# A change to a kernel

A Trainium2 kernel in raw Bass. Each change is traced through the code before it is run; then its result is given, and at the end why.

## The inputs

From the reference program:

~~~python
kernel_name = 'mk_macaron_d1_jaxref_r8_8198d4'
~~~

The reference program's inputs, by name, type and shape:

~~~text
L0_attn_x: float32 [2, 1024, 256]
L0_attn_Wq: float32 [256, 256]
L0_attn_bq: float32 [256]
L0_attn_Wk: float32 [256, 64]
L0_attn_bk: float32 [64]
L0_attn_Wv: float32 [256, 64]
L0_attn_bv: float32 [64]
L0_attn_Wo: float32 [256, 256]
L0_attn_bo: float32 [256]
L0_ffn_w_gate: float32 [256, 1024]
L0_ffn_w_up: float32 [256, 1024]
L0_ffn_w_down: float32 [1024, 256]
~~~

## The kernel

This version passes the check below. Parts that the changes do not touch are left out, as marked.

~~~python
import concourse.bass as bass
from concourse import mybir
from collections import namedtuple
from contextlib import ExitStack
F32 = mybir.dt.float32
F32R = mybir.dt.float32r
BF16 = mybir.dt.bfloat16
ALU = mybir.AluOpType
ACT = mybir.ActivationFunctionType
P = 128
EPS = 1e-5
ROPE_BASE = 10000.0
# ... lines 13 to 23 left out
def run(nc, ctx, *phases):
    block = ctx.enter_context(nc.Block())
    @block.tensor
    def _(pe):
# ... lines 28 to 30 left out
    def _(act):
# ... lines 32 to 34 left out
    def _(dve):
# ... lines 36 to 38 left out
    def _(pool):
# ... lines 40 to 42 left out
    def _(sp):
# ... lines 44 to 47 left out
        self.nc, self.at = nc, at
# ... lines 49 to 54 left out
        at = self.at
# ... lines 56 to 64 left out
def banks(nc, groups):
    with ExitStack() as listed:
        return [[listed.enter_context(nc.psum_tensor(name, shape, F32)) for name, shape in group] for group in groups]
class NormedChunks:
    def __init__(self, nc, ctx, tag, x, ident, N, keep_all=False, region=None, xt_ps=None):
        self.keep_all = keep_all
        _, self.TILES, self.C = x.shape
        self.x, self.ident, self.N = x, ident, N
        self.TPC = N // P
        self.KT = self.C // P
        TPC, C, KT = self.TPC, self.C, self.KT
        def sb(name, shape, dt):
            if region is not None:
                return region.take(f"{tag}_{name}", shape, dt)
            return ctx.enter_context(nc.sbuf_tensor(f"{tag}_{name}", shape, dt))
        def sem(name):
            return ctx.enter_context(nc.semaphore(f"{tag}_{name}"))
# ... lines 82 to 90 left out
        self.xt_ps = xt_ps if xt_ps is not None else ctx.enter_context(nc.psum_tensor(f"{tag}_xt_ps", [P, KT, N], F32))
# ... lines 92 to 101 left out
    def kept(self, c, t, tiles=1):
# ... lines 103 to 105 left out
    def statistics(self, dve, c):
# ... lines 107 to 110 left out
        for t in range(self.TPC):
            wait_apart(dve, self.stats_step, c * self.TPC + t + 1, self.passed)
            last = dve.bn_aggr(self.mean_var[:, self.kept(c, t), :].rearrange("p a c -> p (a c)"),
                               self.stats[:, t, :])
        last.then_inc(self.stats_ready, 1)
# ... lines 116 to 119 left out
        tiles = self.kept(c, 0, self.TPC)
# ... lines 121 to 129 left out
    def transpose(self, pe, c):
        for t in range(self.TPC):
            pe.wait_ge(self.xn_ready, c * self.TPC + t + 1)
            for k in range(self.KT):
                last = pe.transpose(self.xt_ps[:, k, t * P:(t + 1) * P], self.xn[:, t, k * P:(k + 1) * P],
                                    self.ident[:])
        last.then_inc(self.xt_done, 1)
# ... lines 137 to 149 left out
    def products(self, pe, c, k, weights, banks, first_use):
        for n, (w_part, xt, ready) in enumerate(((0, self.xt_hi, self.hi_ready), (1, self.xt_hi, None),
# ... lines 152 to 154 left out
            for w, bank in zip(weights, banks):
                last = pe.matmul(bank, w[w_part], xt[:, k, :], start=(k == 0 and n == 0), stop=(k == self.KT - 1 and n == 2))
        return last
XLoads = namedtuple("XLoads", "pieces ident_ready ident_bf raw")
class WeightLoads:
    def __init__(self, nc, ctx, tag, loads):
        self.loads = loads
        self.loaded = [ctx.enter_context(nc.semaphore(f"{tag}_loaded{n}")) for n in range(len(loads))]
        self.hi_ready = ctx.enter_context(nc.semaphore(f"{tag}_w_hi_ready"))
        self.ready = ctx.enter_context(nc.semaphore(f"{tag}_w_ready"))
    def high_parts(self, act, n):
        _, _, read, hi, _ = self.loads[n]
        act.wait_ge(self.loaded[n], 16)
        act.activation(hi, read, ACT.Copy).then_inc(self.hi_ready, 1)
    def low_parts(self, dve, n):
        _, _, read, hi, lo = self.loads[n]
        dve.wait_ge(self.hi_ready, n + 1)
        dve.tensor_tensor(lo, read, hi.bitcast(F32), ALU.subtract).then_inc(self.ready, 1)
    def load(self, sp, n):
        dram, tile, *_ = self.loads[n]
        sp.dma_start(tile, dram).then_inc(self.loaded[n], 16)
Tiles = namedtuple("Tiles", "normed region gu y_ps")
Joined = namedtuple("Joined", "take_bank y_free project fill tiles_ready")
Follower = namedtuple("Follower", "high_weights low_weights first_units second_chunk second_tiles")
def ffn_programs(nc, ctx, tag, x, weights, tiles, first_loads=None, out_rows=None, joined=None, follower=None):
    _, TILES, C = x.shape
    KT = C // P
    wg, wu, wd = weights
    BLKS = wd[0].shape[1]
    J = 4
    N = 512
# ... lines 186 to 189 left out
    TPH = TPC // HALVES
    LAST = (CHUNKS * BLKS - 1) * J
    assert BLKS == 2 and CHUNKS >= 3
    def sb(name, shape, dt):
        return tiles.region.take(f"{tag}_{name}", shape, dt)
    def sem(name):
        return ctx.enter_context(nc.semaphore(f"{tag}_{name}"))
    normed, gu, y_ps = tiles.normed, tiles.gu, tiles.y_ps
# ... lines 198 to 228 left out
    def tensor(pe):
        def gate_up(c, blk, j, first):
# ... lines 231 to 235 left out
            if blk == BLKS - 1 and j == J - 1:
                for k in range(KT):
                    last = normed.products(pe, c, k, [[part[:, k, blk, j, :] for part in w] for w in (wg, wu)],
                                           [ps[:] for ps in gu[i]], first_use=False)
                    if k == 0:
                        last.then_inc(normed.xt_used, 1)
                last.then_inc(up_done, 1)
            else:
                for w, ps in zip((wg, wu), gu[i]):
                    for k in range(KT):
                        last = normed.products(pe, c, k, [[part[:, k, blk, j, :] for part in w]], [ps[:]],
                                               first_use=(blk == 0 and j == 0 and w is wg))
                    last.then_inc(gate_done if w is wg else up_done, 1)
        def down_tile(blk, j, t):
            rows = slice(t * P, (t + 1) * P)
            for m, (hp, wp) in enumerate(((hs_hi, wd[0]), (hs_hi, wd[1]), (hs_lo, wd[0]))):
                last = pe.matmul(y_ps[:, t, :], hp[:, blk, j, rows], wp[:, blk, j, :],
# ... lines 253 to 255 left out
            return last
        def down(c, blk, j):
# ... lines 258 to 264 left out
            for t in range(TPC):
                last = down_tile(blk, j, t)
            if j == J - 1:
                last.then_inc(hs_free, 1)
# ... lines 269 to 315 left out
    def scalar(act):
# ... lines 317 to 321 left out
        def last_high_part(half, j):
            act.wait_ge(hs_ready, LAST + half * J + j + 1)
            cols = slice(half * TPH * P, (half + 1) * TPH * P)
            act.activation(hs_hi[:, BLKS - 1, j, cols], hs[:, j, cols], ACT.Copy).then_inc(hi_ready, 1)
        def stage(c, blk, hidden=True, sparse=True, more=True):
            for j in range(J):
# ... lines 328 to 334 left out
                elif hidden:
# ... lines 336 to 372 left out
    def vector(dve):
# ... lines 374 to 411 left out
        def last_keep(half, j):
            op, bound = (ALU.is_le, 0.0) if j % 2 else (ALU.is_ge, 1.0)
            dve.wait_ge(dve_step, (CHUNKS * BLKS - 1) * SPARSIFY_STEPS + 7 + j)
            cols = slice(half * TPH * P, (half + 1) * TPH * P)
            dve.scalar_tensor_tensor(out=hs[:, j, cols], in0=rank[:, j, cols], scalar=bound, in1=h[:, BLKS - 1, j, cols],
                                     op0=op, op1=ALU.mult).then_inc(hs_ready, 1)
        def last_low_part(half, j):
            dve.wait_ge(hi_ready, LAST + half * J + j + 1)
            cols = slice(half * TPH * P, (half + 1) * TPH * P)
            dve.tensor_tensor(hs_lo[:, BLKS - 1, j, cols], hs[:, j, cols], hs_hi[:, BLKS - 1, j, cols].bitcast(F32),
# ... lines 422 to 497 left out
    def gpsimd(pool):
# ... lines 499 to 506 left out
        if first_loads:
            make_identity(pool, normed.ident, x_loads.ident_ready)
            pool.wait_ge(x_loads.ident_ready, 2)
            pool.tensor_copy(x_loads.ident_bf[:], normed.ident[:]).then_inc(x_loads.ident_ready, 1)
# ... lines 511 to 538 left out
def qkv_programs(nc, ctx, x, normed, FIRST, w_raw, raw_loaded, bias_cols, bv_row, cos_t, sin_t, q_rows, k_rows, v, group_rows, region, qk_ps, hooks):
    N = 512
# ... lines 541 to 544 left out
    _, KVH, _, HD = v.shape
    KV = KVH * HD
    def sb(name, shape, dt):
        return region.take(f"qkv_{name}", shape, dt)
    def sem(name):
        return ctx.enter_context(nc.semaphore(f"qkv_{name}"))
    TPC, KT = normed.TPC, normed.KT
# ... lines 552 to 554 left out
    T = group_rows.T
    cos = sb("cos", [P, T], F32)
    sin = sb("sin", [P, T], F32)
# ... lines 558 to 563 left out
    DIFFERENCES = group_rows.DIFFERENCES
    assert 2 * N == T and 2 * KV == P and 2 * DIFFERENCES == N
    def has_differences(c, u):
        return u == QM and c % 2 == 0
    def key_columns(c):
        start = c * N // T * group_rows.K_COLUMNS
        return bass.ds(start + c * N % T, N), bass.ds(start + T, DIFFERENCES)
# ... lines 571 to 586 left out
    stored = group_rows.stored
    def unit(pe, c, u, more=True):
# ... lines 589 to 594 left out
        for k in range(KT):
            cols = [slice((2 * u + which) * P, (2 * u + which + 1) * P) for which in range(2)]
            last = normed.products(pe, n, k, [[part[:, k, col] for part in (w_hi, w_lo)] for col in cols],
                                   [ps[:] for ps in qk_ps[u]], first_use=(u == 0))
            if k == 0 and u == UNITS - 1:
                last.then_inc(normed.xt_used, 1)
        last.then_inc(qk_done, 1)
    def values(pe, c):
        col = 2 * UNITS * P
        for t in range(TPC):
            rows = slice(t * P, (t + 1) * P)
            n = 0
            for k in range(KT):
                for ws, xs in ((w_hi, normed.xt_hi), (w_lo, normed.xt_hi), (w_hi, normed.xt_lo)):
                    last = pe.matmul(v_ps[:, t, :], xs[:, k, rows], ws[:, k, col:col + KV],
                                     start=(n == 0 and t == 0), stop=(n == 3 * KT - 1), skip_group_check=True)
                    n += 1
        last.then_inc(v_done, 1)
# ... lines 613 to 635 left out
    FILLS = {(e, UNITS - 1): [(e, h) for h in range(group_rows.QPK)] for e in range(2)}
    def scalar(act):
        def high(c, u):
            n = c * UNITS + u
            act.wait_ge(turned_ready, n + 1)
            act.wait_ge(stored[u][0], 16 * group_rows.stores(u, c))
            act.activation(parts[:, u, 0, :], turned[:, u, :], ACT.Copy).then_inc(hi_ready, 1)
        def chunk(c, last=False):
            for u in range(UNITS):
                turn = u == UNITS - 2 and not last
# ... lines 646 to 649 left out
                for e, h in FILLS.get((c, u), ()):
                    group_rows.fill_q(act, e, h)
# ... lines 652 to 655 left out
        act.wait_ge(group_rows.zero_ready, 1)
        for c in range(0, CHUNKS - 1):
            chunk(c)
        chunk(CHUNKS - 1, last=True)
    def turn(dve, c, u):
# ... lines 661 to 664 left out
        tokens = slice(c * N % T, c * N % T + N)
# ... lines 666 to 670 left out
    def take_values(dve, c):
        dve.wait_ge(v_done, c + 1)
        dve.tensor_tensor(v[:, :, bass.ds(c * TPC, TPC), :], v_ps.rearrange("p t (h d) -> p h t d", d=HD),
                          bv[:].rearrange("p (h d) -> p h d", d=HD)[:, :, None, :].to_broadcast([P, KVH, TPC, HD]),
# ... lines 675 to 699 left out
    def gpsimd(pool):
# ... lines 701 to 708 left out
        def low(c, u):
            pool.wait_ge(hi_ready, c * UNITS + u + 1)
            pool.wait_ge(stored[u][1], 16 * group_rows.stores(u, c))
# ... lines 712 to 719 left out
        pool.memset(group_rows.zero[:], 0.0).then_inc(group_rows.zero_ready, 1)
# ... lines 721 to 725 left out
    def sync(sp):
# ... lines 727 to 744 left out
        FIRST_BATCH = T // N
        for c in range(FIRST_BATCH):
            store(c)
        group_rows.wait_stored(sp, FIRST_BATCH)
        sp.wait_ge(group_rows.filled, 1)
        sp.wait_ge(group_rows.q_filled, group_rows.QPK)
        group_rows.load_m(sp, 0)
        for c in range(FIRST_BATCH, CHUNKS):
            store(c)
            if c == FIRST_BATCH:
                group_rows.copy_s(sp, 0)
                sp.wait_ge(group_rows.filled, 2)
                sp.wait_ge(group_rows.q_filled, 2 * group_rows.QPK)
                group_rows.load_m(sp, 1)
    def banks_free(pe, bank):
        if bank == "m":
# ... lines 761 to 765 left out
class GroupRows:
# ... lines 767 to 770 left out
    DIFFERENCES = 256
    def __init__(self, nc, ctx, region, q_rows, k_rows, T, HD):
        HEADS, KVH = q_rows.shape[0] // HD, k_rows.shape[0] // HD
        self.T, self.KVH, self.QPK, self.ROWS = T, KVH, HEADS // KVH, q_rows.shape[1] * HD
        self.K_COLUMNS = T + self.DIFFERENCES
        self.q_groups = q_rows.rearrange("(g i d) r t -> g (d r) i t", i=self.QPK, d=HD)
        self.k_groups = k_rows.rearrange("(g d) r t -> g (d r) t", d=HD)
        self.s_lane, self.m_lane = slice(0, self.LANE), slice(self.LANE, 2 * self.LANE)
        self.s_rows, self.m_rows = slice(0, self.ROWS), slice(self.LANE, self.LANE + self.ROWS)
        self.at, self.q, self.k = {}, [], []
        for e in range(2):
            self.at[e] = region.at
            self.q.append(region.take(f"q{e}", [P, self.QC, self.QPK, T // self.QC], F32R))
            self.k.append(region.take(f"k{e}", [P, self.K_COLUMNS], F32R))
        self.zero = region.take("zero", [P, 1], F32)
        self.zero_ready = ctx.enter_context(nc.semaphore("zero_ready"))
        self.filled = ctx.enter_context(nc.semaphore("rows_filled"))
        self.q_filled = ctx.enter_context(nc.semaphore("rows_q_filled"))
        self.s_loaded = [ctx.enter_context(nc.semaphore(f"s_loaded{e}")) for e in range(2)]
        self.m_loaded = [ctx.enter_context(nc.semaphore(f"m_loaded{e}")) for e in range(2)]
        self.stored = [[ctx.enter_context(nc.semaphore(f"rows_stored{u}_{part}")) for part in range(2)] for u in range(3)]
# ... lines 792 to 797 left out
    def fill_q(self, act, e, piece):
        qc, first = piece // 2, piece % 2 * self.QPK // 2
        part = self.q[e][:, qc, first:first + self.QPK // 2, :].rearrange("p h t -> p (h t)")
        act.activation(part, self.zero[:].to_broadcast([P, self.T]), ACT.Copy).then_inc(self.q_filled, 1)
    def fill_k(self, pool, e):
        pool.memset(self.k[e][:].bitcast(F32), -1.0).then_inc(self.filled, 1)
    def copy_s(self, sp, g):
        e = g % 2
        sp.wait_ge(self.m_loaded[e], 16 * self.M_LOADS * (g // 2 + 1))
        for tile in (self.q[e][:].rearrange("p q h t -> p (q h t)"), self.k[e][:, :self.T]):
            sp.dma_start(tile[self.s_rows].bitcast(F32), tile[self.m_rows].bitcast(F32)).then_inc(self.s_loaded[e], 16)
    def load_m(self, sp, g):
        e, b, head = g % 2, g // self.KVH, g % self.KVH
        tokens = slice(b * self.T, (b + 1) * self.T)
        for qc in range(self.QC):
            part = slice(tokens.start + qc * self.T // self.QC, tokens.start + (qc + 1) * self.T // self.QC)
            sp.dma_start(self.q[e][self.m_rows, qc].bitcast(F32), self.q_groups[bass.ds(head, 1), :, :, part]
                         .rearrange("g r i t -> r (g i) t")).then_inc(self.m_loaded[e], 16)
        columns = slice(b * self.K_COLUMNS, (b + 1) * self.K_COLUMNS)
        sp.dma_start(self.k[e][self.m_rows].bitcast(F32), self.k_groups[bass.ds(head, 1), :, columns]
                     .rearrange("g r t -> r (g t)")).then_inc(self.m_loaded[e], 16)
class Output:
    def __init__(self, nc, ctx, late, hole, x, wo_rows, den_rows, inverse_rows, KVH, QPK, HD, T, N, y_banks):
        self.hole = hole
        self.x, self.wo_rows, self.KVH, self.QPK, self.HD, self.T, self.N = x, wo_rows, KVH, QPK, HD, T, N
        _, TILES, C = x.shape
        self.KT = C // P
        self.QC = T // N
        self.HEADS = C // HD
        self.PER_K = P // HD
        KT = self.KT
        assert QPK * 32 == P and KT == 2 and TILES * P == 2 * T
        tokens = TILES * P
        def sem(name):
            return ctx.enter_context(nc.semaphore(f"out_{name}"))
        at = late.at
        self.num = late.take("out_num", [P, KT, tokens], F32)
        self.at_lo = late.take("out_at_lo", [P, KT, tokens], F32R, over=at)
        at = late.at
# ... lines 837 to 839 left out
        at = hole.at
# ... lines 841 to 844 left out
        self.den_parts = [hole.take(f"out_den_parts{b}", [P, cols], F32, over=at + 4 * sum(self.den_cols[:b]))
                          for b, cols in enumerate(self.den_cols)]
# ... lines 847 to 851 left out
        self.stored = [[sem(f"stored{e}_{qc}") for qc in range(self.QC)] for e in range(2)]
# ... lines 853 to 874 left out
    def columns(self, b, qc):
        return slice(b * self.T + qc * self.N, b * self.T + (qc + 1) * self.N)
    def den_row(self, b, k, qc):
        return (qc * self.HEADS + k * self.PER_K) if b == 0 else (self.QC * self.HEADS + qc * self.PER_K)
    def store(self, queue, sums, g, qc, numerators=True, denominators=True):
        b, head = g // self.KVH, g % self.KVH * self.QPK
        k, first = head // self.PER_K, head % self.PER_K
        cols, HD, stored = self.columns(b, qc), self.HD, self.stored[g % 2][qc]
        for h in range(self.QPK):
            rows = slice((first + h) * HD, (first + h + 1) * HD)
            if self.direct(g) and denominators:
                queue.dma_start(self.den[rows, k, cols], sums[qc][32 * h + HD:32 * h + 2 * HD]).then_inc(stored, 16)
            if numerators:
                queue.dma_start(self.num[rows, k, cols], sums[qc][32 * h:32 * h + HD]).then_inc(stored, 16)
        if not self.direct(g):
            row = self.den_row(b, k, qc) + first
            queue.dma_start(self.den_rows[row:row + self.QPK], sums[qc][HD:P:32]).then_inc(stored, 16)
# ... lines 892 to 904 left out
    def store_inverse(self, sp, b):
        sp.wait_ge(self.inverted, sum(self.inverse_pieces(n) for n in range(b + 1)))
        columns = self.inverse_rows[:, self.ROW_SPANS[b], :].rearrange("d r (s c) -> (r s) d c", c=self.den_cols[b])
        sp.dma_start(columns, self.den_parts[b][:][:, None, :].to_broadcast([P, self.HD, self.den_cols[b]]))\
# ... lines 909 to 916 left out
    def split(self, pool, n):
# ... lines 918 to 920 left out
        cols = self.columns(b, qc)
        num, hi = self.num[:, k, cols], self.at_hi[:, k, cols]
        pool.tensor_tensor(num, num, self.den[:, k, cols], ALU.mult).then_inc(self.quotient_ready, 1)
# ... lines 924 to 926 left out
        pool.tensor_tensor(self.at_lo[:, k, cols], num, hi.bitcast(F32), ALU.subtract).then_inc(self.lo_ready, 1)
# ... lines 928 to 936 left out
        at = self.columns(1, qc).start + piece * self.PIECE
        part = self.den[:, 1, at:at + self.PIECE]
        dve.reciprocal(part, part).then_inc(self.last_inverted, 1)
    def last_split(self, dve, qc):
        cols = self.columns(1, qc)
        num, hi = self.num[:, 1, cols], self.at_hi[:, 1, cols]
        dve.wait_ge(self.last_inverted, self.PIECES * (qc + 1))
        dve.tensor_tensor(num, num, self.den[:, 1, cols], ALU.mult).then_inc(self.last_quotient, 1)
        dve.wait_ge(self.last_quotient, qc + 1)
        dve.tensor_copy(hi, num).then_inc(self.last_hi_ready, 1)
        dve.wait_ge(self.last_hi_ready, qc + 1)
        dve.tensor_tensor(self.at_lo[:, 1, cols], num, hi.bitcast(F32), ALU.subtract).then_inc(self.last_lo_ready, 1)
    def project(self, pe, pair):
        b, qc = divmod(pair // 2, self.QC)
        if pair == 0:
            pe.wait_ge(self.wo_lo_ready, 1)
        pe.wait_ge(self.lo_ready, len(self.EARLY) if b else self.KT * (qc + 1))
        if b == 1:
            pe.wait_ge(self.last_lo_ready, qc + 1)
        if pair >= 2:
            pe.wait_ge(self.y_added, pair - 1)
        for half in range(2):
            rows = slice((2 * pair + half) * P, (2 * pair + half + 1) * P)
            n = 0
            for k in range(self.KT):
                for at, wo in ((self.at_hi, self.wo[0]), (self.at_hi, self.wo[1]), (self.at_lo, self.wo[0])):
                    last = pe.matmul(self.y_ps[pair % 2][:, half, :], at[:, k, rows], wo[:, k, :],
                                     start=(half == 0 and n == 0), stop=(n == 3 * self.KT - 1), skip_group_check=True)
                    n += 1
        last.then_inc(self.y_done, 1)
    def add(self, dve, pair, x_biased):
        dve.wait_ge(x_biased, 2 * pair + 2)
# ... lines 969 to 975 stand in the diff
    SHIFT = 2
    KVH = v.shape[1]
    B = x.shape[1] * P // T
    GROUPS = B * KVH
    QPK = group_rows.QPK
    KB = T // P
    N = 512
    QC = T // N
    TPC = N // P
    SCALE = 1.0 / float(HD) ** 0.5
    assert QPK == 4 and QC == 2 and GROUPS % 2 == 0 and ROWS + SHIFT <= group_rows.LANE
    S_UNITS = []
    for qc in range(QC):
        full = [(kb, 0, N, 0) for kb in range(TPC * qc)]
        ends = [(TPC * qc + i, i * P, N - i * P, i * P) for i in range(TPC)]
        joined = (ends[3][0], ends[3][1], P, 0)
        S_UNITS += [(qc, [piece]) for piece in full + ends[:1]] + [(qc, [ends[2]]), (qc, [ends[1], joined])]
    SU = len(S_UNITS)
    SPAN = [slice(min(at for *_, at in pieces), N) for _, pieces in S_UNITS]
    MASKS = [[at for kb, _, _, at in pieces if kb >= TPC * qc] for qc, pieces in S_UNITS]
    DIAGONAL = [u for u in range(SU) if MASKS[u]]
    CHUNK_FIRST = [[q for q, _ in S_UNITS].index(qc) for qc in range(QC)]
    CHUNK_LAST = [first - 1 for first in CHUNK_FIRST[1:]] + [SU - 1]
    M_UNITS = [(t, h, kc, min(N, (t + 1) * P - kc * N)) for t in range(KB) for kc in range(t // TPC + 1)
               for h in range(QPK)]
    MU = len(M_UNITS)
    MU_HALF = TPC * QPK
    HALF = group_rows.DIFFERENCES
# ... lines 1004 to 1006 left out
    assert 2 * HALF == N and len(PAIRED) == 2 * PAIRS
    def width(unit):
        return HALF if unit in PAIRED else unit[3]
    def fills(half):
        of = {cols: [unit for unit in half if unit[3] == cols and unit not in PAIRED] for cols in (P, 2 * P, 3 * P, N)}
# ... lines 1012 to 1014 left out
        kinds = [[[unit] for unit in of[N]], [three_one[0], twos[0], *three_one[1:3], twos[1], three_one[3]],
                 [list(pair) for pair in zip(paired[::2], paired[1::2])]]
        count = sum(map(len, kinds))
        shares = [len(kind) / count for kind in kinds]
        for i in range(count):
            left = [k for k in range(len(kinds)) if kinds[k]]
            yield kinds[max(left, key=lambda k: (i + 1) * shares[k] - shares[k] * count + len(kinds[k]))].pop(0)
    M_FILLS = [*fills(M_UNITS[:MU_HALF]), *fills(M_UNITS[MU_HALF:])]
    M_UNITS = [unit for fill in M_FILLS for unit in fill]
    FILL_AT = [i for i, fill in enumerate(M_FILLS) for _ in fill]
    FILL_FIRST = [FILL_AT.index(i) for i in range(len(M_FILLS))]
    FILL_LAST = [first + len(fill) - 1 for first, fill in zip(FILL_FIRST, M_FILLS)]
    COLUMNS = [slice(0, width(unit)) if unit is fill[0] else slice(N - width(unit), N) for fill in M_FILLS for unit in fill]
    PAIR_AT = [m for m in FILL_FIRST if M_UNITS[m] in PAIRED]
    assert len(M_UNITS) == MU and all(sum(map(width, fill)) == N for fill in M_FILLS)
    assert len(PAIR_AT) == PAIRS and all(M_UNITS[m + 1] in PAIRED for m in PAIR_AT)
    AHEAD = 2
    M_BANKS = 3
    S_BANKS = 4
    GAINS = 2
    LAST = GROUPS - 1
    ORDER = ("ssmdsmvmsssmmdsmvssmmsssmsmvtmsdm"
             "msdmsvmsmssmvsmsmsvmssmsmsvsssmms"
             "smsvtmsssmsmvsmssmvmsm")
    FIRST_MAXIMA = MU_HALF
    FIRST_TURNS = (26, 11)
# ... lines 1041 to 1046 stand in the diff
    def steps(g):
        count = dict.fromkeys("smtvd", 0)
        for kind in ORDER:
            n = count[kind]
            count[kind] += 1
            if kind == "s":
                n += (g * SU + AHEAD) * QPK
                if FIRST_HEADS <= n < GROUPS * SU * QPK:
                    yield kind, n
            elif kind == "m":
                fill = FILL_AT[FIRST_MAXIMA] + n
                first = (g + 1 + fill // len(M_FILLS)) * MU
                for m in range(FILL_FIRST[fill % len(M_FILLS)], FILL_LAST[fill % len(M_FILLS)] + 1):
                    if first + m < GROUPS * MU:
                        yield kind, first + m
            elif kind == "v":
                if n + g * SU >= LEAD_IN:
                    yield kind, n + g * SU
            else:
                n += (g + 1) * (QC if kind == "t" else PAIRS)
                if n < GROUPS * (QC if kind == "t" else PAIRS):
                    yield kind, n
    def lead_in():
        heads = 0
        for n in range(MU + FIRST_MAXIMA):
            for turn, after in enumerate((FIRST_TURNS[0], MU + FIRST_TURNS[1])):
                if n == after:
                    yield "t", turn
            for pair, at in enumerate(PAIR_AT):
                if n == FILL_FIRST[FILL_AT[at] - FIRST_GAINS]:
                    yield "d", pair
            yield "m", n
            if (n >= MU or (n >= S_FROM and (n - S_FROM) % 2 == 0)) and heads < FIRST_HEADS:
                yield "s", heads
                heads += 1
    ALL_STEPS = [*lead_in(), *(step for g in range(GROUPS) for step in steps(g))]
    RING = [step for step in ALL_STEPS if step[0] == "t" or (step[0] == "m" and step[1] % MU in FILL_FIRST)]
    RING_BANK = {step: i % M_BANKS for i, step in enumerate(RING)}
    BANK_USER = dict(zip(RING[M_BANKS:], RING))
    def turn_bank(n):
        return RING_BANK["t", n]
    def unit_bank(n):
        return RING_BANK["m", n - n % MU + FILL_FIRST[FILL_AT[n % MU]]]
    def sb(name, shape, dt):
        return region.take(f"att_{name}", shape, dt)
    def sem(name):
        return ctx.enter_context(nc.semaphore(f"att_{name}"))
    vs = [sb(f"vs{e}", [P, KB, 32], F32) for e in range(2)]
    probs = [sb(f"probs{i}", [P, QPK, N], F32) for i in range(5)]
    causal = sb("causal", [P, N], F32)
    scratch = [sb(f"scratch{i}", [P, N], BF16) for i in range(M_BANKS)]
    gains = [output.hole.take(f"att_gains{i}", [P, N], F32) for i in range(GAINS)]
    maxima = sb("maxima", [P, QPK, KB, QC], F32)
    top = sb("top", [P, QPK, TPC], F32)
    shift = [sb(f"shift{i}", [P, SHIFT, QPK, TPC], BF16) for i in range(QC)]
    TURNED = SHIFT * QPK * TPC
    shift_rows = sb("shift_t", [TURNED * QC, P], F32R)
    shift_t = [shift_rows[TURNED * qc:TURNED * (qc + 1)] for qc in range(QC)]
    sums = [sb(f"sums{qc}", [P, N], F32) for qc in range(QC)]
    bo = sb("bo", [P, x.shape[2]], F32)
    t_ps = [ps[:TURNED, :P // 2].bitcast(BF16) for ps in m_ps]
    masks_ready = sem("masks_ready")
    ones_ready = sem("ones_ready")
    s_loaded = group_rows.s_loaded
    shift_loaded = [sem(f"shift_loaded{i}") for i in range(QC)]
    last_shift_loaded = sem("last_shift_loaded")
    bo_loaded = sem("bo_loaded")
    v_staged = sem("v_staged")
    m_done = sem("m_done")
    m_taken = sem("m_taken")
    gap_done = sem("gap_done")
    gain_ready = sem("gain_ready")
    top_ready = sem("top_ready")
    high_ready = sem("high_ready")
    shift_ready = sem("shift_ready")
    t_done = sem("t_done")
    shift_t_ready = sem("shift_t_ready")
    s_done = sem("s_done")
    exp_done = sem("exp_done")
    masked = sem("masked")
    pv_done = sem("pv_done")
    o_taken = sem("o_taken")
    passed = sem("passed")
    x_biased = sem("x_biased")
    banks_free, v_ready = earlier
    WEIGHTS_AT = 2
    FIRST_SCORES = FILL_FIRST[M_BANKS]
    STAGE_AT = LEAD_IN
    assert FIRST_HEADS <= (MU - S_FROM + 1) // 2 + FIRST_TURNS[1]
    PAIR_AFTER = {1: 0, 2: 1, 5: 2, 6: 3}
    TURN_AFTER = 7
    INVERT = {GROUPS // 2 + 2: 0, GROUPS // 2 + 6: 1}
    INVERT_AT = (6, 12, 18, 24)
    SPLIT = {GROUPS // 2 + 3: (0, 1), GROUPS // 2 + 4: (2, 3), GROUPS // 2 + 6: (4, 5)}
    FIVE_HEADS = range((LAST * SU + AHEAD) * QPK, (LAST * SU + TURN_AFTER + 1) * QPK)
    s_all = [*s_ps, *m_spare]
    USUAL, FIVE, END = range(S_BANKS), (1, 2, 3, 4, 5), (1, 2, 3)
    S_BANK, S_USER = {}, {}
    last_use, last_user = [-1] * len(s_all), [None] * len(s_all)
    for i, step in enumerate(step for step in ALL_STEPS if step[0] in "sd"):
        allowed = USUAL
        if step[0] == "s" and step[1] >= FIVE_HEADS.start:
            allowed = FIVE if step[1] in FIVE_HEADS else END
        bank = min(allowed, key=last_use.__getitem__)
        S_BANK[step], S_USER[step] = bank, last_user[bank]
        last_use[bank], last_user[bank] = i, step
    def wait_score_bank(pe, step):
        if S_USER[step] is not None:
            kind, n = S_USER[step]
            pe.wait_ge(exp_done if kind == "s" else gain_ready, n + 1)
        elif S_BANK[step] >= S_BANKS:
            pe.wait_ge(m_taken, GROUPS * MU)
            pe.wait_ge(shift_t_ready, GROUPS * QC)
    def wait_bank(pe, step):
        if step in BANK_USER:
            kind, n = BANK_USER[step]
            if kind == "m":
                pe.wait_ge(m_taken, n - n % MU + FILL_LAST[FILL_AT[n % MU]] + 1)
            else:
                pe.wait_ge(shift_t_ready, n + 1)
    def maximum_scores(pe, n):
        g, m = divmod(n, MU)
        t, h, kc, cols = M_UNITS[m]
        if m == 0:
            pe.wait_ge(m_loaded[g % 2], 16 * group_rows.M_LOADS * (g // 2 + 1))
        wait_bank(pe, ("m", n))
        keys = slice(HALF, N) if M_UNITS[m] in PAIRED else slice(kc * N, kc * N + cols)
        pe.matmul(m_ps[unit_bank(n)][:, COLUMNS[m]], q[g % 2][m_lane, t // TPC, h, t % TPC * P:(t % TPC + 1) * P], k[g % 2][m_lane, keys],
                  start=True, stop=True).then_inc(m_done, 1)
    def gap_scores(pe, n):
        g, pair = divmod(n, PAIRS)
        wait_score_bank(pe, ("d", n))
        for m in (PAIR_AT[pair], PAIR_AT[pair] + 1):
            t, h, _, _ = M_UNITS[m]
# ... lines 1181 to 1186 stand in the diff
        pe.transpose(t_ps[turn_bank(n)], shift[n % QC][:].rearrange("p s h t -> p (s h t)"), ident_bf[:]).then_inc(t_done, 1)
    def first_scores(pe):
        banks_free(pe, "m")
        for n in range(FIRST_SCORES):
            maximum_scores(pe, n)
    def tensor(pe):
        def s_head(n):
            g, u, h = n // (SU * QPK), n // QPK % SU, n % QPK
            qc, pieces = S_UNITS[u]
            if h == 0 and u == 0:
                pe.wait_ge(s_loaded[g % 2], 16 * 2 * (g // 2 + 1))
            if h == 0 and u in CHUNK_FIRST:
                pe.wait_ge(shift_loaded[qc], 16 * SHIFT * (g + 1))
            wait_score_bank(pe, ("s", n))
            lane = m_lane if g == LAST and u > CHUNK_FIRST[1] and h % 2 else s_lane
            if lane is m_lane and (u, h) == (CHUNK_FIRST[1] + 1, 1):
                pe.wait_ge(last_shift_loaded, 16 * SHIFT)
            for kb, q0, w, at in pieces:
                last = pe.matmul(s_all[S_BANK["s", n]][:, at:at + w], k[g % 2][lane, kb * P:(kb + 1) * P],
                                 q[g % 2][lane, qc, h, q0:q0 + w], start=True, stop=True)
            last.then_inc(s_done, 1)
        def value_unit(g, u):
            qc, pieces = S_UNITS[u]
            n = g * SU + u
            if u == 0:
# ... lines 1212 to 1217 left out
            for kb, q0, w, at in pieces:
                for h in range(QPK):
                    last = pe.matmul(o_ps[32 * h:32 * (h + 1), q0:q0 + w], vs[g % 2][:, kb, :],
                                     probs[u % len(probs)][:, h, at:at + w],
                                     start=(u in CHUNK_FIRST), stop=(u in CHUNK_LAST), skip_group_check=True)
            last.then_inc(pv_done, 1)
        def group(g):
            for kind, n in steps(g):
                if kind == "s":
                    s_head(n)
                elif kind == "m":
                    maximum_scores(pe, n)
                elif kind == "d":
                    gap_scores(pe, n)
                elif kind == "t":
                    turn_shift(pe, n)
                else:
                    u = n % SU
                    value_unit(g, u)
                    if g == LAST and u in PAIR_AFTER:
                        if PAIR_AFTER[u] == 0:
                            pe.wait_ge(m_taken, GROUPS * MU)
                            pe.wait_ge(shift_t_ready, GROUPS * QC)
                        output.project(pe, PAIR_AFTER[u])
                    if g == LAST and u == TURN_AFTER:
# ... lines 1243 to 1252 stand in the diff
                s_head(n)
            elif kind == "d":
                gap_scores(pe, n)
            elif n >= FIRST_SCORES:
                maximum_scores(pe, n)
        for u in range(LEAD_IN):
            value_unit(0, u)
        for g in range(GROUPS):
            group(g)
    def m_unit(dve, g, m):
        t, h, kc, n = M_UNITS[m]
        bank, at = unit_bank(g * MU + m), COLUMNS[m]
        top_of = maxima[:, h, t, kc:kc + 1]
        if m in FILL_FIRST:
            wait_apart(dve, m_done, g * MU + FILL_LAST[FILL_AT[m]] + 1, passed)
        if M_UNITS[m] in PAIRED:
            pair = PAIR_AT.index(FILL_FIRST[FILL_AT[m]]) + g * PAIRS
            if m in FILL_FIRST:
                dve.wait_ge(gain_ready, pair + 1)
            dve.tensor_tensor_reduce(out=scratch[bank][:, at], in0=m_ps[bank][:, at], in1=gains[pair % GAINS][:, at], scale=1.0,
                                     scalar=LOWEST, op0=ALU.add, op1=ALU.max, accum_out=top_of).then_inc(m_taken, 1)
        elif kc == t // TPC:
            dve.tensor_tensor_reduce(out=scratch[bank][:, at], in0=m_ps[bank][:, at], in1=causal[:, N - n:], scale=1.0,
                                     scalar=LOWEST, op0=ALU.add, op1=ALU.max, accum_out=top_of).then_inc(m_taken, 1)
        else:
            dve.tensor_reduce(top_of, m_ps[bank][:, at], mybir.AxisListType.X, ALU.max).then_inc(m_taken, 1)
    def first_maxima(dve):
# ... lines 1280 to 1282 left out
        for m in range(FIRST_SCORES):
            m_unit(dve, 0, m)
    def vector(dve):
        def join_maxima(g):
            dve.wait_ge(m_taken, (g + 1) * MU)
# ... lines 1288 to 1290 left out
        def group(g):
            for m in range(MU):
                if g and m == 0:
                    dve.wait_ge(shift_ready, QC * (g - 1) + 1)
                if g or m >= FIRST_SCORES:
                    m_unit(dve, g, m)
                if g in INVERT and m in INVERT_AT[:output.inverse_pieces(INVERT[g])]:
                    output.invert(dve, INVERT[g], INVERT_AT.index(m))
# ... lines 1299 to 1301 left out
        output.add(dve, 0, x_biased)
        output.add(dve, 1, x_biased)
# ... lines 1304 to 1306 left out
        for piece in range(output.PIECES):
            output.last_invert(dve, 0, piece)
        output.add(dve, 2, x_biased)
        output.last_split(dve, 0)
        output.add(dve, 3, x_biased)
        normed.both_parts(dve, 0)
    def scalar(act):
        def exponentials(n):
# ... lines 1315 to 1318 left out
            act.activation(probs[u % len(probs)][:, h, SPAN[u]], s_all[S_BANK["s", n]][:, SPAN[u]], ACT.Exp,
                           scale=SCALE).then_inc(exp_done, 1)
        def take_gain(n):
            act.wait_ge(gap_done, n + 1)
            if n >= GAINS:
                g, pair = divmod(n - GAINS, PAIRS)
                act.wait_ge(m_taken, g * MU + PAIR_AT[pair] + 2)
            act.activation(gains[n % GAINS][:], s_all[S_BANK["d", n]][:], ACT.Relu).then_inc(gain_ready, 1)
# ... lines 1327 to 1330 left out
        def take_sums(g, qc):
            act.wait_ge(pv_done, g * SU + CHUNK_LAST[qc] + 1 + len(probs))
            if g:
                output.wait_stored(act, g - 1, qc)
            act.activation(sums[qc][:], o_ps[:], ACT.Copy).then_inc(o_taken, 1)
        for kind, n in lead_in():
            if kind == "s":
                exponentials(n)
            elif kind == "t":
                take_shift(n)
            elif kind == "d":
                take_gain(n)
        ended = []
        for g in range(GROUPS):
            for kind, n in steps(g):
# ... lines 1346 to 1349 left out
                elif kind == "t":
                    take_shift(n)
                elif kind == "d":
                    take_gain(n)
                elif kind == "v" and n % SU in CHUNK_LAST:
# ... lines 1355 to 1357 left out
        output.store(act, sums, LAST, QC - 1, numerators=False)
    def gpsimd(pool):
# ... lines 1360 to 1365 left out
        def stage_values(g):
# ... lines 1367 to 1369 left out
            pool.tensor_copy(vs[g % 2][:, :, 0:HD], v[:, head, b * KB:(b + 1) * KB, :]).then_inc(v_staged, 1)
        def add_bias(g):
            tile = x[:, g:g + 1, :].rearrange("p a c -> p (a c)")
            pool.tensor_tensor(tile, tile, bo[:], ALU.add).then_inc(x_biased, 1)
        def split_maxima(g, qc):
# ... lines 1375 to 1377 left out
            else:
                pool.wait_ge(m_taken, g * MU + MU_HALF)
# ... lines 1380 to 1384 left out
        def mask_behind(n):
            g, u = n // (SU * QPK), n // QPK % SU
            if n % QPK == QPK - 1 and u in DIAGONAL:
                mask(g, u)
                if u == CHUNK_LAST[0]:
                    add_bias(g)
                    if g == WEIGHTS_AT + 1:
                        output.split_weights(pool)
                    for chunk in SPLIT.get(g, ()):
                        output.split(pool, chunk)
                    if g == LAST:
                        normed.inverse_deviation(pool, 0)
        def group(g):
            for kind, n in steps(g):
                if kind == "s":
                    mask_behind(n)
                elif kind == "m" and n % MU == MU_HALF + 1:
                    split_maxima(n // MU, 0)
                elif kind == "m" and n % MU == MU - 1:
                    split_maxima(n // MU, 1)
                elif kind == "v" and n % SU == STAGE_AT and g < LAST:
# ... lines 1406 to 1410 left out
        for e in range(2):
            pool.memset(vs[e][:, :, HD:2 * HD], 1.0).then_inc(ones_ready, 1)
# ... lines 1413 to 1427 left out
    def sync(sp):
        LOADS = group_rows.LOADS
        load_m = group_rows.load_m
# ... lines 1431 to 1434 left out
        def load_shift(g, qc):
            sp.wait_ge(shift_t_ready, QC * g + qc + 1)
            for part in range(SHIFT):
                sp.dma_start(*turned_row(s_lane, g, qc, part)).then_inc(shift_loaded[qc], 16)
# ... lines 1439 to 1441 left out
        def store_sums(g, qc):
            sp.wait_ge(o_taken, QC * g + qc + 1)
            output.store(sp, sums, g, qc, denominators=(g, qc) != (LAST, QC - 1))
        def next_m(g):
            sp.wait_ge(s_loaded[g % 2], 16 * LOADS * (g // 2 + 1))
            sp.wait_ge(m_done, MU * (g + 1))
            if g + 2 == KVH:
                group_rows.wait_stored(sp, GROUPS // KVH * QC)
            load_m(sp, g + 2)
        def group(g):
            if g < LAST:
                sp.wait_ge(s_done, QPK * SU * g)
                group_rows.copy_s(sp, g + 1)
                load_shift(g + 1, 0)
            store_sums(g, 0)
            if g + 2 in INVERT:
                output.load_denominators(sp, INVERT[g + 2])
# ... lines 1459 to 1462 left out
            if g + 1 in INVERT:
                output.store_inverse(sp, INVERT[g + 1])
            if g + 3 < GROUPS:
                next_m(g + 1)
            if g == WEIGHTS_AT:
                sp.dma_start(output.wo_raw[:], output.wo_rows).then_inc(output.wo_loaded, 16)
            if g + 1 in INVERT:
                output.spread(sp, INVERT[g + 1])
            store_sums(g, 1)
        sp.dma_start(bo[:], bo_row.partition_broadcast(P)).then_inc(bo_loaded, 16)
# ... lines 1473 to 1479 left out
    def y_free(pe):
        pe.wait_ge(output.y_added, len(PAIR_AFTER) * B)
    def project(pe, blk, j):
        pair = {(0, 0): 4, (0, 1): 5, (1, 1): 6, (1, 3): 7}.get((blk, j))
        if pair is not None:
            output.project(pe, pair)
    def fill(dve, blk, j):
        if (blk, j) == (0, 0):
            output.add(dve, 4, x_biased)
        if (blk, j) == (0, 1):
            output.add(dve, 5, x_biased)
            output.last_invert(dve, 1, 0)
        if (blk, j) == (0, 2):
            for piece in range(1, output.PIECES):
                output.last_invert(dve, 1, piece)
        if (blk, j) == (0, 3):
            output.last_split(dve, 1)
        if (blk, j) == (1, 1):
            output.add(dve, 6, x_biased)
        if (blk, j) == (1, 3):
            output.add(dve, 7, x_biased)
    def tiles_ready(dve, c):
        dve.wait_ge(output.y_added, TPC // 2 * (c + 1))
    return Programs(tensor, scalar, vector, gpsimd, sync), before_groups, first_scores, first_maxima, (take_bank, y_free, project, fill, tiles_ready)
def build(nc, x_in, w_qkv, bias_cols, bv, w_o, bo, w_gate, w_up, w_down, cos_t, sin_t, out, HD=8, SPLIT=4):
    B, T, C = x_in.shape
    TILES = B * T // P
    HID = w_gate.shape[1]
    KT, BLKS, J = C // P, HID // 512, 4
    FIRST = 512 // P
    KV = bv.shape[0]
    KVH = KV // HD
    with ExitStack() as ctx:
        def sb(name, shape, dt, on=ctx):
            return on.enter_context(nc.sbuf_tensor(name, shape, dt))
        x = sb("x", [P, TILES, C], F32)
        ident = sb("ident", [P, P], F32)
        ident_bf = sb("ident_bf", [P, P], BF16)
# ... lines 1518 to 1520 left out
        wd = [sb(f"wd_{n}", [P, BLKS, J, C], F32R) for n in parts]
        x_rows = x_in.rearrange("b (t p) c -> p (b t) c", p=P)
        out_rows = out.rearrange("b (t p) c -> p (b t) c", p=P)
        q_rows = nc.dram_tensor("q_rows", [C, SPLIT, B * T], F32).ap()
        k_rows = nc.dram_tensor("k_rows", [KV, SPLIT, B * (T + GroupRows.DIFFERENCES)], F32).ap()
        den_rows = nc.dram_tensor("den_rows", [3 * P // 4, FIRST * P], F32).ap()
        inverse_rows = nc.dram_tensor("inverse_rows", [HD, 3 * P // 4, FIRST * P], F32).ap()
        N = FIRST * P
# ... lines 1529 to 1532 left out
        v = low.take("v", [P, KVH, TILES, HD], F32)
        group_rows = GroupRows(nc, ctx, low, q_rows, k_rows, T, HD)
# ... lines 1535 to 1540 left out
        _, qk = banks(nc, [[("qkv_unused", [P, KT, N])],
                           [(f"qkv_{w}{u}", [P, N]) for u in range(3) for w in ("plain", "swapped")]])
        qk_ps = [qk[2 * u:2 * u + 2] for u in range(3)]
        m_ps, s_ps, (o_ps,) = banks(nc, [[(f"att_m_ps{i}", [P, N]) for i in range(3)], [(f"att_s_ps{i}", [P, N]) for i in range(4)],
                                         [("att_o_ps", [P, N])]])
        m_spare = m_ps[:2]
        _, out_ps = banks(nc, [[("out_unused", [P, KT, N])], [(f"out_y_ps{i}", [P, 2, C]) for i in range(2)]])
# ... lines 1548 to 1555 left out
        normed1 = NormedChunks(nc, ctx, "ffn1", x, ident, N, xt_ps=xt1, region=usual)
# ... lines 1557 to 1560 left out
                loads.append((w.rearrange("(k p) n -> p k n", p=P)[:, :, b * 512:(b + 1) * 512], raw_w[:, b],
                              raw_w[:, b].rearrange("p k (q j) -> p k j q", j=J), hi[:, :, b], lo[:, :, b]))
        for b in range(BLKS):
            loads.append((w_down.rearrange("(b p j) c -> p b j c", p=P, j=J)[:, b], raw_d[:, b], raw_d[:, b],
                          wd[0][:, b], wd[1][:, b]))
        qkv_raw_loaded = ctx.enter_context(nc.semaphore("qkv_raw_loaded"))
        x_loads = XLoads([(x[:, :FIRST], x_rows[:, :FIRST]), (x[:, FIRST:], x_rows[:, FIRST:])],
                         ctx.enter_context(nc.semaphore("ident_ready")), ident_bf,
                         (qkv_raw[:], w_qkv.rearrange("(k p) n -> p k n", p=P), qkv_raw_loaded))
        weights_home = Region(nc, above)
        turned_home = Region(nc, late_at)
        qkv_homes = Homes(turned_home, dict.fromkeys([f"qkv_{n}" for n in ("w_hi", "w_lo", "biases", "bv", "cos", "sin")], weights_home))
        between = {"fills": []}
        qkv, follower, earlier = qkv_programs(nc, ctx, x, normed1, TILES // FIRST, qkv_raw[:], qkv_raw_loaded, bias_cols, bv, cos_t, sin_t,
                                              q_rows, k_rows, v, group_rows, qkv_homes, qk_ps, between)
        assert weights_home.at <= raw.at and turned_home.at <= end
        ffn1 = ffn_programs(nc, ctx, "ffn1", x, (wg, wu, wd), Tiles(normed1, homes1, [[gate10, up10], [gate11, up11]], y1),
                            first_loads=(x_loads, WeightLoads(nc, ctx, "ffn1", loads)), follower=follower)
        assert kept.at <= above and usual.at <= end
        hole = Region(nc, bottom)
        m_hole, s_hole = (Region(nc, group_rows.at[e]) for e in range(2))
        normed2 = NormedChunks(nc, ctx, "ffn2", x, ident, N, xt_ps=xt2,
                               region=Homes(hole, {"ffn2_xn": m_hole, "ffn2_xt_hi": m_hole, "ffn2_xt_lo": m_hole}))
        late_hole = Region(nc, hole.at)
        att_region = Region(nc, above)
# ... lines 1586 to 1592 stand in the diff
        homes2 = Homes(s_hole, {**dict.fromkeys(("ffn2_silu", "ffn2_rank", "ffn2_both_low", "ffn2_tilt"), late_hole), "ffn2_hs": m_hole})
        ffn2 = ffn_programs(nc, ctx, "ffn2", x, (wg, wu, wd), Tiles(normed2, homes2, [[gate20, up20], [gate21, up21]], y2),
                            out_rows=out_rows, joined=Joined(*hooks))
        assert late_hole.at <= group_rows.at[0] and m_hole.at <= group_rows.at[1] and s_hole.at <= late_at
        run(nc, ctx, ffn1, qkv, attention, ffn2)
def rope_tables(T, HD):
    import numpy as np
    inverse = (1.0 / np.float32(ROPE_BASE) ** (np.arange(0, HD, 2, dtype=np.float32) / np.float32(HD))).astype(np.float32)
    angles = np.outer(np.arange(T, dtype=np.float32), inverse).astype(np.float32)
    cos = np.repeat(np.cos(angles), 2, axis=1).T
    sin = np.repeat(np.sin(angles), 2, axis=1).T * np.tile(np.array([[-1.0], [1.0]], np.float32), (HD // 2, 1))
    return (np.ascontiguousarray(np.tile(cos, (P // HD, 1)), dtype=np.float32),
            np.ascontiguousarray(np.tile(sin, (P // HD, 1)), dtype=np.float32))
def swapped(a):
    return a.reshape(*a.shape[:-1], -1, 2)[..., ::-1].reshape(a.shape)
def kernel(**inputs):
    import numpy as np
    import concourse.bacc as bacc
    from concourse.bass_utils import run_bass_kernel_spmd
    a = {name.split("_", 1)[1]: np.asarray(value) for name, value in inputs.items()}
    x = a["attn_x"]
    B, T, C = x.shape
    HD = 8
    wq, wk, bq, bk = a["attn_Wq"], a["attn_Wk"], a["attn_bq"], a["attn_bk"]
    tiles = [wq[:, :P], wq[:, P:], np.concatenate([wk, wk], axis=1)]
# ... lines 1618 to 1620 left out
    cos_t, sin_t = rope_tables(T, HD)
    arrays = {"x": x, "w_qkv": w_qkv, "bias_cols": bias_cols, "bv": a["attn_bv"], "w_o": a["attn_Wo"], "bo": a["attn_bo"],
# ... lines 1623 to 1631 left out
~~~

## The check

Each version is built for the chip and then run in the instruction-level simulator with its race detector on. The run must end, and the outputs must be finite and agree with the reference within bounds. A version can fail by a data race, a semaphore race, a deadlock, NaN or inf, wrong values, a read of memory that it has not written, or a refusal by the build. The simulator fills memory that was never written with NaN and refuses most reads of bytes that still belong to an earlier tile.

## Change 1, to the kernel above

~~~diff
--- before.py
+++ after.py
@@ -969,7 +969,7 @@
         dve.wait_ge(self.y_done, pair + 1)
         rows = self.x[:, 2 * pair:2 * pair + 2, :].rearrange("p t c -> p (t c)")
         dve.tensor_tensor(rows, self.y_ps[pair % 2][:].rearrange("p t c -> p (t c)"), rows, ALU.add).then_inc(self.y_added, 1)
-def attention_programs(nc, ctx, group_rows, v, region, s_ps, m_ps, m_spare, o_ps, output, normed, ident_bf, x, bo_row, T, HD, earlier):
+def attention_programs(nc, ctx, group_rows, v, region, s_ps, m_ps, m_spare, o_ps, output, normed, ident_bf, x, bo_row, wd, T, HD, earlier):
     q, k, m_loaded = group_rows.q, group_rows.k, group_rows.m_loaded
     s_lane, m_lane = group_rows.s_lane, group_rows.m_lane
     ROWS = group_rows.ROWS
@@ -1041,6 +1041,8 @@
     FIRST_GAINS = 4
     S_FROM = 38
     LEAD_IN = 1
+    FIRST_SPARES = 4
+    SPARES = (N, N, HALF)
     FIRST_HEADS = (AHEAD + LEAD_IN) * QPK
     assert [ORDER.count(kind) for kind in "smtvd"] == [SU * QPK, len(M_FILLS), QC, SU, PAIRS]
     assert FIRST_MAXIMA in FILL_FIRST
@@ -1181,6 +1183,9 @@
             last = pe.matmul(s_all[S_BANK["d", n]][:, COLUMNS[m]], q[g % 2][m_lane, t // TPC, h, t % TPC * P:(t % TPC + 1) * P],
                              k[g % 2][m_lane, T:T + HALF], start=True, stop=True)
         last.then_inc(gap_done, 1)
+    def spare_product(pe, bank, cols):
+        pe.matmul(bank[:, :cols], wd[0][s_lane, 0, 0, :P], wd[0][s_lane, 0, :cols // HALF].rearrange("p j c -> p (j c)"),
+                  start=True, stop=True)
     def turn_shift(pe, n):
         pe.wait_ge(shift_ready, n + 1)
         wait_bank(pe, ("t", n))
@@ -1243,10 +1248,19 @@
                         normed.transpose(pe, 0)
         pe.sem_inc(pv_done, len(probs))
         taken = False
+        fill_heads = 0
+        for _ in range(FIRST_SPARES):
+            spare_product(pe, s_all[0], N)
         for kind, n in lead_in():
             if kind in "sd" and not taken:
                 banks_free(pe, "s")
                 taken = True
+            if kind == "s":
+                fill_heads += 1
+            if kind == "m" and n >= FIRST_SCORES and n % MU in FILL_FIRST:
+                for cols in SPARES[fill_heads:]:
+                    spare_product(pe, o_ps if taken else s_all[0], cols)
+                fill_heads = 0
             if kind == "t":
                 turn_shift(pe, n)
             elif kind == "s":
@@ -1586,7 +1600,7 @@
         late = Region(nc, late_at)
         output = Output(nc, ctx, late, hole, x, w_o.rearrange("(k p) n -> p k n", p=P), den_rows, inverse_rows, KVH, C // HD // KVH, HD, T, N, out_ps)
         attention, before_groups, first_scores, first_maxima, hooks = attention_programs(
-            nc, ctx, group_rows, v, att_region, s_ps, m_ps, m_spare, o_ps, output, normed2, ident_bf, x, bo, T, HD, earlier)
+            nc, ctx, group_rows, v, att_region, s_ps, m_ps, m_spare, o_ps, output, normed2, ident_bf, x, bo, wd, T, HD, earlier)
         between["fills"] += [lambda pool: group_rows.fill_k(pool, 0), before_groups, lambda pool: group_rows.fill_k(pool, 1)]
         between["first_scores"], between["first_maxima"] = first_scores, first_maxima
         assert att_region.at <= late_at and hole.at <= v_at
~~~

### Trace

1. The diff, hunk by hunk.
- Hunks 1 and 5: `wd` (two tiles `[P, BLKS, J, C]`, F32R) is passed into `attention_programs`.
- Hunk 2: `FIRST_SPARES = 4`, `SPARES = (N, N, HALF)` = (512, 512, 256).
- Hunk 3: `spare_product`, one matmul with `start=True, stop=True`. It reads `wd[0]` on `s_lane` and writes `bank[:, :cols]`, with no wait and no increment.
- Hunk 4: four spares into `s_all[0]` before the lead-in loop. Further spares go before each fill-opening "m" step, into `s_all[0]` until `taken` and into `o_ps` after it.

2. Operands. `KT == 2` gives C = 256, and `HALF` = 256. The stationary operand is `wd[0][s_lane, 0, 0, :P]`, LANE rows by 128 columns. The moving operand for cols = 512 is `:2` of j, which is 2 × 256 = 512 contiguous columns; for cols = 256 it is one j. The output `[128, 512]` F32 is one 2 KiB bank. Both operands start at partition 0, and `s_head` also feeds F32R on `s_lane`. `LANE` is left out. The shapes agree.

3. Who writes `wd[0]` before this read? `high_parts` on ScalarE writes it, `low_parts` waits on `hi_ready` and increments `w_ready`, and ffn1's `down_tile` consumes it on TensorE. `run(nc, ctx, ffn1, qkv, attention, ffn2)` puts ffn1's TensorE program first, so the spares follow matmuls that already read block 0. The wait itself is in left-out lines. No later writer is printed, and ffn2 reuses the same weights.

4. Physical banks. `banks` enters all tensors on one `ExitStack` and frees them on return, so separate calls alias the same eight banks. Each call lists 8 banks or fewer. Taking allocation in listing order, which the `_unused` placeholders exist to steer:
- qkv: `qkv_unused` `[P, 2, 512]` takes banks 0-1, `qk_ps[0]` 2-3, `qk_ps[1]` 4-5, `qk_ps[2]` 6-7.
- attention: `m_ps` takes 0-2, `s_ps` 3-6, `o_ps` 7.

So `s_all[0]` is bank 3, the bank of `qkv_swapped0`, and `o_ps` is bank 7, the bank of `qkv_swapped2`. The home of qkv's `v_ps` is left out.

5. Lead-in counts. T = 1024 (`2 * N == T`), KB = 8, TPC = 4, so MU = 4·4 + 4·2·4 = 48 and `MU_HALF` = 16. The first half has widths 128, 256, 384 and 512, four heads each, giving 4 + 6 = 10 fills, which start at m = 0, ... within 0..15. `FIRST_SCORES = FILL_FIRST[3]` is therefore between 3 and 6. The first "d" comes at `FILL_FIRST[FILL_AT[at] - 4]`. `PAIRED` is left out. Paired units have full-width keys, which puts them in the second half, so `FILL_AT[at]` ≥ 10 and the first "d" is at fill 6 or later. The first "s" comes at n = 38. Before `banks_free(pe, "s")` TensorE issues four spares, then three spares at each of fills 3, 4 and 5 at least, all into bank 3.

6. Is bank 3 free of VectorE's reads of `qkv_swapped0` when the first four spares write it? The passing code makes its first write to an s bank only after `banks_free(pe, "s")`. The spares stand above that call. What TensorE has waited on earlier decides it.
- `first_scores` runs `banks_free(pe, "m")` and then writes `m_ps[0..2]`. Bank 2 is `qkv_plain0`.
- The "m" release therefore has to cover `turn(dve, c, 0)` of the last chunk, since the passing version writes bank 2 straight after it.
- `turn` for unit 0 reads both `qkv_plain0` and `qkv_swapped0`. The "s" release is the one needed for banks 4-6, which belong to units 1 and 2, and those are turned later.

The bodies of `banks_free` and `turn` are left out. Whether the "m" wait counts the end of `turn` or only its read of the plain bank is not printed. `between["first_scores"]` hands `first_scores` to qkv's TensorE program, which `run` places before attention's. The choice of bank 3 alone before `taken` fits a wait on the whole unit-0 turn.

7. Spares against later users of bank 3. The first score-bank step gets `min(allowed, key=last_use...)` = bank index 0 with `S_USER` None, so its matmul overwrites `s_all[0]` after the spares. The Trainium skill, "PSUM — Partial Sum Buffer", states that matmuls start and complete in program order. That matmul has `start=True`, and its `gap_done` or `s_done` increment fires after the spares. `take_gain` reads all 512 columns, which the two paired 256-column matmuls rewrite. From that step on `taken` is True, so no spare touches bank 3 while ScalarE reads it.

8. Row tiles. The spares use `s_lane` rows. The first "d" step writes bank 3 from `m_lane` rows. The same skill page warns that two row tiles writing one bank at once collide. Between the last bank-3 spare and that write stand at least one `m_lane` matmul of `maximum_scores` and the semaphore waits of `banks_free(pe, "s")`. Matmuls on the `m_lane` row group follow that one in order. For `o_ps`, the lead-in ends with `m_lane` matmuls into other banks before `value_unit(0, 0)`, whose operands start at partition 0 like the spares. The overlap window is narrow in both cases.

9. Is `o_ps` free once `taken` is set? Bank 7 is `qkv_swapped2`. The "s" release has to cover bank 6, `qkv_plain2`, which the same unit-2 turn of the last chunk reads. The waits at the head of `value_unit` for `u == 0` (lines 1212-1217) are left out. `v_ready` is returned apart from `banks_free` and may concern only the SBUF tile `v`. If `v_ps` lives in bank 7 and is released only through the `v_staged` chain, a spare would race `take_values`; nothing printed shows that.

10. Spares against the accumulation in `o_ps`. All spares into `o_ps` are inside the lead-in loop, and `value_unit(0, 0)` follows it. Unit 0 is in `CHUNK_FIRST` = [0, 3] with piece (0, 0, 512, 0). Each head writes its 32 partitions over all 512 columns with `start=True`, which clears the written-bits of its quadrant and overwrites. The first ScalarE read, `take_sums(0, 0)`, waits on `pv_done` ≥ 0 + 2 + 1 + 5 = 8, which comes later still. No spare value survives.

11. Counts and contents. The spares carry no `then_inc`, so `m_done`, `s_done` and `pv_done` keep their totals, and no wait is added that could close a cycle. `SPARES[fill_heads:]` is empty for 3 or more heads. At n = 48..63, `n % MU` selects the fills of group 1, still within the lead-in. The products of finite weights are finite. No SBUF or PSUM space is added.

12. Weighing. Shapes, semaphore counts and final values close on printed lines. No fault is certain. The riskiest new access is the first four writes to `s_all[0]` ahead of `banks_free(pe, "s")`. It is closed by `banks_free(pe, "m")` in `first_scores`, because bank 3 shares qkv unit 0 with bank 2. The second risk is `o_ps` after the "s" release, paired the same way with bank 6. A data race on PSUM is the possible failure if either release is narrower than a whole turn. The forecast is that the version passes.

Verdict before the run: it passes the check (chance of passing: 66 in 100).

### Result

The version failed with a data race.

~~~text
PsumBankConflict: PSUM bank conflict (core 0): PE WRITE(att_s_ps0) and the earlier PE WRITE(att_s_ps0) both use PSUM bank 3, partitions 0-31, and nothing orders them: the earlier instruction is PE instruction #1107 and engine PE is only synchronized with PE instructions through #1095. PSUM collision: two Tensor Engine matmuls from different row tiles (stationary operands at SBUF partitions 0 and 64, tiling mode 64x128) write the same PSUM bank quadrant (partitions 0-127 and 0-127) without ordering. The PE array runs different row tiles of one tiling mode concurrently; on trn2 this is NRT error 1004 (PSUM_COLLISION) at 4 or more fp32 columns per matmul and silently wrong sums at 1-2 columns.
Prior Instruction I-1454 :  PE Matmult out=[dt.float32@att_s_ps0_set:[[512, 128], [1, 256]]] in=[dt.float32r@wd_hi_set:[[2048, 64], [1, 256]], dt.float32r@wd_hi_set:[[2048, 64], [1, 128]]] start_tensor_calc=True stop_tensor_calc=True tile_size=(64, 128) tile_position=(0, 0) 
Current Instruction I-1458 :  PE Matmult wait:S[qkv_by_ready]>=12 out=[dt.float32@att_s_ps0_set:[[512, 128], [1, 256]]] in=[dt.float32r@k0_52_set+82944:[[1280, 64], [1, 256]], dt.float32r@q0_51_set+264704:[[4096, 64], [1, 128]]] start_tensor_calc=True stop_tensor_calc=True tile_size=(64, 128) tile_position=(64, 0) 
~~~

## Trying a fix

Step 8 found it. Spare I-1454 (PE #1107, `s_lane`, row 0) and the first gap matmul I-1458 (`m_lane`, row 64) share bank 3; waits reach only #1095. Bank-3 spares must use the gap matmul's row tile; `o_ps` spares can keep theirs.

~~~diff
--- before.py
+++ after.py
@@ -1184,6 +1184,6 @@
                              k[g % 2][m_lane, T:T + HALF], start=True, stop=True)
         last.then_inc(gap_done, 1)
-    def spare_product(pe, bank, cols):
-        pe.matmul(bank[:, :cols], wd[0][s_lane, 0, 0, :P], wd[0][s_lane, 0, :cols // HALF].rearrange("p j c -> p (j c)"),
+    def spare_product(pe, bank, cols, lane):
+        pe.matmul(bank[:, :cols], wd[0][lane, 0, 0, :P], wd[0][lane, 0, :cols // HALF].rearrange("p j c -> p (j c)"),
                   start=True, stop=True)
     def turn_shift(pe, n):
@@ -1251,5 +1251,5 @@
         fill_heads = 0
         for _ in range(FIRST_SPARES):
-            spare_product(pe, s_all[0], N)
+            spare_product(pe, s_all[0], N, m_lane)
         for kind, n in lead_in():
             if kind in "sd" and not taken:
@@ -1260,5 +1260,8 @@
             if kind == "m" and n >= FIRST_SCORES and n % MU in FILL_FIRST:
                 for cols in SPARES[fill_heads:]:
-                    spare_product(pe, o_ps if taken else s_all[0], cols)
+                    if taken:
+                        spare_product(pe, o_ps, cols, s_lane)
+                    else:
+                        spare_product(pe, s_all[0], cols, m_lane)
                 fill_heads = 0
             if kind == "t":
~~~

Bank-3 spares and the first gap matmuls now share row tile (64, 0), where queue order is enough. `wd[0]` has 128 partitions, so its upper rows are equally loaded, and no count or space changes. The remaining risk is `o_ps`: late spares in mode 64x128 precede `value_unit` matmuls that span all rows, and its release from the qkv phase rests on left-out waits. Both start at row 0, so a pass is likely. Chance of passing: 77 in 100.

The patched version passed the check.

The pass confirms that giving the bank-3 spares `m_lane` closes the reported pair; the `o_ps` spares were accepted on `s_lane`, and `m_lane` there was not tried. The patched version was not run on a chip. It cures the fault and keeps every spare's count and width. "must use the gap matmul's row tile" is too strong: a wait on the last spare's completion would also order the pair.

## Why change 1 failed

The Trainium skill, "PSUM — Partial Sum Buffer", leaves it to software to synchronise different row tiles that write one bank; within one row tile, queue order is enough. Before the change, score matmuls of both lanes reused the score banks only behind `wait_score_bank`'s wait on `exp_done` or `gain_ready`, or, at the first use of an `m_spare` bank, on `m_taken` and `shift_t_ready`. The spares are outside `S_USER`, so no such wait stood between them and the first gap matmul. An actual overlap on a chip gives error 1004.

The trace in hindsight. Step 8 named the exact pair and the rule, then released it: "The overlap window is narrow in both cases." It took an intervening `m_lane` matmul and the waits of `banks_free(pe, "s")` as order, and neither was shown to follow the spare's completion. The printed code leaves the pair open: `spare_product` has no `then_inc`, and `wait_score_bank` emits no wait when `S_USER[step]` is None and the bank index is below `S_BANKS`.

Step 7 leaned on "matmuls start and complete in program order". That puts `gap_done` after the spares, but it does not rule out that different row tiles overlap.

Step 5's reason is loose: t = 3 units in the first half are also 512 wide.

Step 12 ranked two other risks and dropped this one. The patched version keeps both, the first spares into `s_all[0]` ahead of `banks_free(pe, "s")` and the later ones into `o_ps` after it, and the simulator accepted them; the waits that release both banks from the qkv phase stand in left-out lines.

To carry over. When a change adds a matmul into a PSUM bank and quadrant that another matmul writes before or after it, compare the start partitions of their operands. If the row tiles differ and the tiling mode is the same, find a wait that follows the earlier matmul's completion or an explicit drain, or put both on one row tile; between different row tiles of one tiling mode, program order and matmuls in between do not count as a wait.
